# A change to a kernel

A Trainium2 kernel in raw Bass. Each change is traced through the code before it is run; then its result is given, and at the end why.

## The inputs

From the reference program:

~~~python
kernel_name = 'mk_adj_preln_d1_adj_r2_a1190a'
_drawn_inputs = setup_inputs
def setup_inputs(seed: int=0):
    np.random.seed(seed)
    _w = jnp.asarray
    def _rec_inputs():
        import jax
        import jax.numpy as jnp
        _gk = jax.random.key(seed)
        x = -0.0005207 + 1.001 * jax.random.normal(jax.random.fold_in(_gk, 1), (4096, 128), jnp.float32)
        _a = jax.random.bernoulli(jax.random.fold_in(_gk, 2), 0.00195312, (4096, 4096))
        _a = jnp.logical_or(_a, jnp.eye(4096, dtype=bool))
        _af = _a.astype(jnp.float32)
        _af = _af * jax.random.uniform(jax.random.fold_in(_gk, 3), (4096, 4096), jnp.float32, 0.05, 1)
        adj = _af
        return (x, adj)
    x, adj = _rec_inputs()
    def _L0_gnn_setup():
        import jax, jax.numpy as jnp
        import numpy as np
        D_IN = 128
        D_ATTN = 64
        STEPS = 2
        TOP_P = 0.9
        TAU = 1.0
        LN_EPS = 1e-05
        N_NODES = 4096
        def _top_p_attention(X, W1, W2, W3):
            q = X @ W1.T @ W2.T
            k = X @ W3.T
            logits = q @ k.T / TAU
            probs = jax.nn.softmax(logits, axis=-1)
            idx = jnp.argsort(-probs, axis=-1)
            sp = jnp.take_along_axis(probs, idx, axis=-1)
            cs = jnp.cumsum(sp, axis=-1)
            keep_sorted = cs - sp < TOP_P
            rows = jnp.arange(probs.shape[0])[:, None]
            mask = jnp.zeros(probs.shape, dtype=bool).at[rows, idx].set(keep_sorted)
            A = probs * mask
            return A / jnp.maximum(A.sum(-1, keepdims=True), 1e-12)
        key = jax.random.key(seed)
        ks = jax.random.split(key, 8)
        N, d, da, steps = (N_NODES, D_IN, D_ATTN, STEPS)
        X = jax.random.normal(ks[0], (N, d), dtype=jnp.float32)
        S = jax.random.uniform(ks[1], (N, N), dtype=jnp.float32)
        W1 = jax.random.normal(ks[2], (da, d), dtype=jnp.float32) / np.sqrt(d)
        W2 = jax.random.normal(ks[3], (da, da), dtype=jnp.float32) / np.sqrt(da)
        W3 = jax.random.normal(ks[4], (da, d), dtype=jnp.float32) / np.sqrt(d)
        U1 = jax.random.normal(ks[5], (steps, d, d), dtype=jnp.float32) / np.sqrt(d)
        U2 = jax.random.normal(ks[6], (steps, d, d), dtype=jnp.float32) / np.sqrt(d)
        ln_g = jnp.ones((d,), dtype=jnp.float32)
        ln_b = jnp.zeros((d,), dtype=jnp.float32)
        return {'X': X, 'S': S, 'W1': W1, 'W2': W2, 'W3': W3, 'U1': U1, 'U2': U2, 'ln_g': ln_g, 'ln_b': ln_b}
    _L0_gnn_all = _L0_gnn_setup()
    _L0_gnn_in = {k: v for k, v in _L0_gnn_all.items() if k in ('W1', 'W2', 'W3', 'U1', 'U2', 'ln_g', 'ln_b')}
    del _L0_gnn_all
    return {'x': x, 'adj': adj, 'L0_gnn_W1': _L0_gnn_in['W1'], 'L0_gnn_W2': _L0_gnn_in['W2'], 'L0_gnn_W3': _L0_gnn_in['W3'], 'L0_gnn_U1': _L0_gnn_in['U1'], 'L0_gnn_U2': _L0_gnn_in['U2'], 'L0_gnn_ln_g': _L0_gnn_in['ln_g'], 'L0_gnn_ln_b': _L0_gnn_in['ln_b']}
def setup_inputs(seed=0):
    import zlib
    import numpy as np
    out = dict(_drawn_inputs(seed))
    spreads = {'L0_gnn_ln_g': (1.0, 0.2), 'L0_gnn_ln_b': (0.0, 0.1)}
    factors = {}
    for name, (base, spread) in spreads.items():
        noise = np.random.default_rng([zlib.crc32(name.encode()), seed]).standard_normal(out[name].shape)
        drawn = base * np.exp(spread * noise) if base else spread * noise
        out[name] = jnp.asarray(drawn.astype(out[name].dtype))
    for name, factor in factors.items():
        out[name] = (out[name] * factor).astype(out[name].dtype)
    return out
~~~

## The kernel

This version passes the check below. Parts that the changes do not touch are left out, as marked.

~~~python
import math
from contextlib import ExitStack
import concourse.bass as bass
from concourse import mybir
F32 = mybir.dt.float32
BF16 = mybir.dt.bfloat16
I32 = mybir.dt.int32
U8 = mybir.dt.uint8
ALU = mybir.AluOpType
ACT = mybir.ActivationFunctionType
AX = mybir.AxisListType
P = 128
STEPS = 2
TOP_P = 0.9
LN_EPS = 1e-5
BANK = 512
BISECTIONS = 42
ROUND = 4e-6
EVALS = (1, 2)
GUESS = ((-14.8658, -0.6017, -0.04, -0.0704, 1.6025),
         (-12.0063, -0.1983, 0.487, -0.7893, 1.3023))
SAMPLE = 1024
AHEAD = (18.0, 17.0)
AHEAD_AGAIN = 14.0
SHRINK = 5.0
FEW = 30.0
PIECES = 16
ROUNDS = 6
def program(nc, x, adj, adj_t, w1, w2_t, w3_t, u1_t, u2_t, ln_g, ln_b, eye, out):
    N, D = x.shape
    DA = w1.shape[0]
    NT = N // P
    LN2 = math.log(2.0)
    LOG_NODES = math.log(N / math.sqrt(2 * math.pi))
    PAIRS = NT // 2
    CHUNK = 2 * BANK
    BUFS = 4
    NC = N // CHUNK
    NB = N // BANK
    JC = 4
    AB = 4
    AC = NT // JC
    FILLS = NT * NB + 2 * PAIRS
    xa_dram = nc.dram_tensor("xa_next", [N, D], F32, kind="Internal").ap()
    xf_dram = nc.dram_tensor("xf_next", [N, D], F32, kind="Internal").ap()
    z_dram = nc.dram_tensor("z_sum", [N, D], F32, kind="Internal").ap()
    def tiled(ap):
        return ap.rearrange("(t p) d -> p t d", p=P)
    with ExitStack() as ctx:
        def sb(name, shape, dt=F32):
            return ctx.enter_context(nc.sbuf_tensor(name, shape, dt))
        def sem(name):
            return ctx.enter_context(nc.semaphore(name))
        ps_logits = ctx.enter_context(nc.psum_tensor("ps_logits", [P, 2, CHUNK], F32))
        ps_turn = ctx.enter_context(nc.psum_tensor("ps_turn", [P, 2, BANK], F32))
        ps_att = ctx.enter_context(nc.psum_tensor("ps_att", [P, BANK], F32))
        ps_adj = ctx.enter_context(nc.psum_tensor("ps_adj", [P, BANK], F32))
        xa = sb("xa", [P, NT, D])
        xf = sb("xf", [P, NT, D])
        bufs = sb("bufs", [P, BUFS, N])
        probs_t = sb("probs_t", [P, NT, 2 * P])
        q_ab = sb("q_ab", [P, N], BF16)
        q_ac = sb("q_ac", [P, N], BF16)
        k_ab = sb("k_ab", [P, N], BF16)
        k_ba = sb("k_ba", [P, N], BF16)
        k_ca = sb("k_ca", [P, N], BF16)
        adj_buf = sb("adj_buf", [P, AB, JC, 2 * P])
        att_t = sb("att_t", [P, 2 * P])
        adj_out_t = sb("adj_out_t", [P, 2 * P])
        fin = sb("fin", [P, 2, 2, 2 * D])
        z_base = fin[:, 0, :, D:2 * D]
        z_pair = sb("z_pair", [P, 2, D])
        eye_sb = sb("eye_sb", [P, P])
        ones = sb("ones", [P, 1])
        zeros = sb("zeros", [P, 1])
        wq2 = sb("wq2", [D, 2, DA])
        wk2 = sb("wk2", [D, 2, DA])
        u_eye = sb("u_eye", [D, 2, 2 * D])
        u_last = sb("u_last", [D, 2, D])
        row_inv = sb("row_inv", [P, NT])
        kept_inv = sb("kept_inv", [P, NT])
        kept = sb("kept", [P, NT])
        chunk_max = sb("chunk_max", [P, NC])
        neg_max = sb("neg_max", [P, BUFS])
        stat = sb("stat", [P, 6, NT])
        s = sb("s", [P, 12])
        tests = sb("tests", [P, 12])
        flags = sb("flags", [P, 4])
        below = sb("below", [P, N])
        unused = sb("unused", [P, N], U8)
        w1_sb = below[0:DA, 0:D]
        w2t_sb = below[0:DA, D:D + DA]
        MOST = NT - 2
        z_most = bufs[:, 0, 0:MOST * D].rearrange("p (t d) -> p t d", d=D)
        adj_rows = xf[:].rearrange("p t d -> p (t d)")
        squares = bufs[:, 1, :].rearrange("p (t d) -> p t d", d=D)
        gain = q_ab[:, 0:2 * D].bitcast(F32)
        shift = q_ab[:, 2 * D:4 * D].bitcast(F32)
        small = sb("small", [P, 8 * PIECES])
        window = sb("window", [P, 8 * ROUNDS])
        window_sum = sb("window_sum", [P, 1 + 8 * ROUNDS])
        window_tmp = sb("window_tmp", [P, 8 * ROUNDS])
        bad = sb("bad", [P, 32])
        bad_t = sb("bad_t", [P, 32])
        bad_any = sb("bad_any", [P, 8])
        raw = sb("raw", [P, BUFS, 4])
        half_mass = sb("half_mass", [P, BUFS, 2])
        mass_of = sb("mass_of", [P, BUFS])
        expo = sb("expo", [P, BUFS, 4])
        point = sb("point", [P, BUFS, 4])
        top_of = sb("top_of", [P, BUFS])
        g = sb("g", [P, BUFS, 20])
        row_tmp = sb("row_tmp", [P, 2])
        row_sum = sb("row_sum", [P, NT])
        minus_one = sb("minus_one", [P, 1])
        halves = sb("halves", [P, 1])
        def build_tile(tile, tiles=2):
            return probs_t[:, tile:tile + tiles, :].rearrange("p a b -> p (a b)")
        x_t = [build_tile(2 * i) for i in range(2)]
        rest = [[build_tile(4 + 4 * i + 2 * w) for w in range(2)] for i in range(2)]
        part = [[[build_tile(12 + 6 * i + 3 * w + m, 1).bitcast(BF16) for m in range(3)] for w in range(2)]
                for i in range(2)]
        loaded_x = sem("loaded_x")
        loaded_w = sem("loaded_w")
        normed = sem("normed")
        squared = sem("squared")
        consts = sem("consts")
        wq_ready = sem("wq_ready")
        w_ready = sem("w_ready")
        xt_ready = sem("xt_ready")
        xt_copied = sem("xt_copied")
        qk_ready = sem("qk_ready")
        part1_ready = sem("part1_ready")
        part1_sub = sem("part1_sub")
        qk_split = sem("qk_split")
        part3_ready = sem("part3_ready")
        k_ba_placed = sem("k_ba_placed")
        k_ca_placed = sem("k_ca_placed")
        logits_ready = sem("logits_ready")
        logits_taken = sem("logits_taken")
        max_ready = sem("max_ready")
        exp_ready = sem("exp_ready")
        masked = sem("masked")
        kept_ready = sem("kept_ready")
        stats_ready = sem("stats_ready")
        guess_ready = sem("guess_ready")
        point_ready = sem("point_ready")
# ... lines 148 to 150 left out
        turn_full = sem("turn_full")
        turn_free = sem("turn_free")
        att_done = sem("att_done")
        att_copied = sem("att_copied")
        adj_done = sem("adj_done")
        adj_copied = sem("adj_copied")
        adj_loaded = [sem(f"adj_loaded{c}") for c in range(AB)]
        adj_used = sem("adj_used")
# ... lines 159 to 176 left out
        norm_parts = ((z_most, MOST, slice(0, MOST)), (z_pair[:], NT - MOST, slice(MOST, NT)))
        block = ctx.enter_context(nc.Block())
        def fill_of_turn(step, t):
            return FILLS * step + NB * t + 2 * max(0, (t - 1) // 2)
        def fill_of_finish(step, p):
            return fill_of_turn(step, min(2 * p + 2, NT - 1)) + NB
# ... lines 183 to 186 left out
        def moves(step, t):
            return EVALS[0] * t if step == 0 else EVALS[0] * NT + EVALS[1] * t
        def evals(step, t):
            return 2 * moves(step, t)
        STORES = 3
        def stored_before(step, p):
            return 16 * (STORES * p if step == 0 else STORES * PAIRS + p)
        @block.sync
        def _(sp):
# ... lines 196 to 205 left out
            def load_adj(step, p, chunks):
                n = AC * (PAIRS * step + p)
                for c in chunks:
                    src = adj_t[c * JC * P:(c + 1) * JC * P, bass.ts(p, 2 * P)].rearrange("(j q) i -> q j i", q=P)
                    if n + c >= AB:
                        sp.wait_ge(adj_used, n - AB + c + 1)
                    sp.dma_start(adj_buf[:, c % AB], src).then_inc(adj_loaded[c % AB], 16)
            def rows(ap, p):
                return tiled(ap)[:, bass.ts(p, 2), :]
            def store(step, p):
                sp.wait_ge(z_ready, PAIRS * step + p + 1)
                sp.dma_start(rows(z_dram, p), z_pair[:]).then_inc(stored, 16)
                if step == 0:
                    sp.dma_start(rows(xa_dram, p), fin[:, 0, :, D:2 * D]).then_inc(stored, 16)
                    sp.dma_start(rows(xf_dram, p), fin[:, 1, :, D:2 * D]).then_inc(stored, 16)
            def load_base(p):
                if p > 0:
                    sp.wait_ge(z_ready, PAIRS + p)
                sp.dma_start(z_base, rows(z_dram, p)).then_inc(z_base_loaded, 16)
            for step in range(STEPS):
                if step == 0:
                    load_adj(0, 0, range(AB))
                for p in range(PAIRS):
                    load_adj(step, p, range(AB, AC))
                    if p < PAIRS - 1:
                        load_adj(step, p + 1, range(AB))
                    if p > 0:
                        store(step, p - 1)
                    if step == 1:
                        load_base(p)
                if step == 0:
                    load_adj(1, 0, range(AB))
                    sp.wait_ge(stored, stored_before(0, PAIRS - 1))
                    sp.wait_ge(rows_summed, NT)
                    sp.dma_start(xf[:, 0:MOST, :], tiled(xf_dram)[:, 0:MOST, :]).then_inc(xf_most_loaded, 16)
                    sp.wait_ge(att_done, PAIRS)
                    sp.dma_start(xa[:, 0:MOST, :], tiled(xa_dram)[:, 0:MOST, :]).then_inc(xa_most_loaded, 16)
                    store(0, PAIRS - 1)
                    sp.wait_ge(stored, stored_before(1, 0))
                    sp.dma_start(xa[:, MOST:NT, :], tiled(xa_dram)[:, MOST:NT, :]).then_inc(xa_last_loaded, 16)
                    sp.dma_start(xf[:, MOST:NT, :], tiled(xf_dram)[:, MOST:NT, :]).then_inc(xf_last_loaded, 16)
            sp.wait_ge(adj_done, STEPS * PAIRS)
            sp.dma_start(xf[:], tiled(x)).then_inc(final_loaded, 16)
            sp.wait_ge(logits_ready, STEPS * NT * NC)
            sp.dma_start(gain, ln_g.unsqueeze(0).to_broadcast([P, D])).then_inc(final_loaded, 16)
            sp.dma_start(shift, ln_b.unsqueeze(0).to_broadcast([P, D])).then_inc(final_loaded, 16)
            sp.wait_ge(turn_full, fill_of_turn(1, NT - BUFS) + NB)
            sp.wait_ge(stored, stored_before(1, PAIRS - 1))
            sp.dma_start(z_most, tiled(z_dram)[:, 0:MOST, :]).then_inc(final_loaded, 16)
            for half, tiles in enumerate((slice(0, MOST), slice(MOST, NT))):
                sp.wait_ge(final_ready, half + 1)
                sp.dma_start(tiled(out)[:, tiles, :], xf[:, tiles, :]).then_inc(out_stored, 16)
            sp.wait_ge(out_stored, 32)
        @block.tensor
        def _(pe):
            pe.wait_ge(loaded_w, 16 * 11)
            for half in range(2):
                mm = pe.matmul(ps_att[:, half * DA:(half + 1) * DA], w1_sb, w2t_sb, start=True, stop=True)
            mm.then_inc(wq_ready, 1)
            def build_qk(step):
                for g in range(NB):
                    n = NB * step + g
                    if step == 0 and g == 0:
                        pe.wait_ge(normed, 1)
                        pe.wait_ge(w_ready, 1)
                    if step == 1 and g == 0:
                        pe.wait_ge(xa_most_loaded, 16)
                        pe.wait_ge(turn_free, FILLS)
                    if step == 1 and g == NB - 1:
                        pe.wait_ge(xa_last_loaded, 16)
                    turn_x(step, g)
                    if g > 0:
                        product(n - 1)
                product(NB * step + NB - 1)
            def turn_x(step, g):
                n = NB * step + g
                if n >= 2:
                    pe.wait_ge(xt_copied, n - 1)
                for j in range(BANK // P):
                    mm = pe.transpose(ps_turn[:, g % 2, j * P:(j + 1) * P], xa[:, 4 * g + j, :], eye_sb[:])
                mm.then_inc(xt_ready, 1)
            def product(n):
                pe.wait_ge(xt_copied, n + 1)
                if n >= 2:
                    pe.wait_ge(part1_sub, 2 * (n - 1))
                for w, weight in enumerate((wq2, wk2)):
                    mm = pe.matmul(ps_logits[:, n % 2, w * BANK:(w + 1) * BANK], weight[:].rearrange("p a b -> p (a b)"),
                                   x_t[n % 2], start=True, stop=True)
                mm.then_inc(qk_ready, 1)
            def logits_of(step, t, chunks=range(NC)):
                for c in chunks:
                    n = NC * NT * step + NC * t + c
                    if n >= 2:
                        pe.wait_ge(logits_taken, n - 1)
                    for b in range(2):
                        dst = ps_logits[:, c % 2, b * BANK:(b + 1) * BANK]
                        cols = slice((2 * c + b) * BANK, (2 * c + b + 1) * BANK)
                        for m, (q, k) in enumerate(((q_ab, k_ab), (q_ab, k_ba), (q_ac, k_ca))):
                            mm = pe.matmul(dst, q[:, bass.ts(t, P)], k[:, cols], start=(m == 0), stop=(m == 2))
                    mm.then_inc(logits_ready, 1)
            def turn(step, t):
                base = fill_of_turn(step, t)
                buf = t % BUFS
                pe.wait_ge(masked, NT * step + t + 1)
                for f in range(NB):
                    if base + f >= 2:
                        pe.wait_ge(turn_free, base + f - 1)
                    for j in range(BANK // P):
                        blk = BANK // P * f + j
                        mm = pe.transpose(ps_turn[:, f % 2, j * P:(j + 1) * P], bufs[:, buf, blk * P:(blk + 1) * P],
                                          eye_sb[:])
                    mm.then_inc(turn_full, 1)
            def att_product(step, p, tiles):
                if 0 in tiles:
                    pe.wait_ge(turn_free, fill_of_turn(step, 2 * p + 1) + NB)
                    if PAIRS * step + p > 0:
                        pe.wait_ge(att_copied, PAIRS * step + p)
                for j in tiles:
                    mm = pe.matmul(ps_att[:, 0:2 * P], xa[:, j, :], probs_t[:, j, :], start=(j == 0), stop=(j == NT - 1))
                if NT - 1 in tiles:
                    mm.then_inc(att_done, 1)
            def adj_product(step, p, chunks):
                n = PAIRS * step + p
                xf_in = xa if step == 0 else xf
                for c in chunks:
                    if c == 0 and n > 0:
                        pe.wait_ge(adj_copied, n)
                    pe.wait_ge(adj_loaded[c % AB], (n * (AC // AB) + c // AB + 1) * 16)
                    for j in range(JC):
                        mm = pe.matmul(ps_adj[:, 0:2 * P], xf_in[:, JC * c + j, :], adj_buf[:, c % AB, j, :],
                                       start=(c == 0 and j == 0), stop=False, skip_group_check=True)
                    mm.then_inc(adj_used, 1)
                if AC - 1 not in chunks:
                    return
                for tile in range(2):
                    mm = pe.matmul(ps_adj[:, tile * P:(tile + 1) * P], xf_in[:, 2 * p + tile, :], eye_sb[:], start=False,
                                   stop=(tile == 1), skip_group_check=True)
                mm.then_inc(adj_done, 1)
            def finish(step, p):
                n = PAIRS * step + p
                base = fill_of_finish(step, p)
                width = 2 * D if step == 0 else D
                for b, (src, ready) in enumerate(((att_t, att_copied), (adj_out_t, adj_copied))):
                    pe.wait_ge(ready, n + 1)
                    pe.wait_ge(turn_free, base + b - 1)
                    for tile in range(2):
                        mm = pe.matmul(ps_turn[:, b, tile * 2 * D:tile * 2 * D + width], src[:, tile * P:(tile + 1) * P],
                                       (u_eye if step == 0 else u_last)[:, b, :], start=True, stop=True)
                    mm.then_inc(turn_full, 1)
            for step in range(STEPS):
                build_qk(step)
                pe.wait_ge(qk_split, NB * (step + 1))
                pe.wait_ge(k_ca_placed, NB * (step + 1))
                pe.wait_ge(k_ba_placed, NB * (step + 1))
                for t in range(3):
                    logits_of(step, t)
                if step == 1:
                    pe.wait_ge(xf_most_loaded, 16)
                    pe.wait_ge(xf_last_loaded, 16)
                for t in range(NT + 1):
                    p, odd = t // 2, t % 2
                    ahead = t + 3 < NT
                    if t > 0:
                        turn(step, t - 1)
                    if ahead:
                        logits_of(step, t + 3, range(0, 2))
                    if odd:
                        adj_product(step, p, range(0, AC // 2))
                    elif p > 0:
                        att_product(step, p - 1, range(0, NT // 2))
                    if ahead:
                        logits_of(step, t + 3, range(2, NC))
                    if odd:
                        adj_product(step, p, range(AC // 2, AC))
                        if p > 0:
                            finish(step, p - 1)
                    elif p > 0:
                        att_product(step, p - 1, range(NT // 2, NT))
                finish(step, PAIRS - 1)
        @block.scalar
        def _(act):
            def load_rows(t):
                if t > 0:
                    act.wait_ge(rows_summed, t)
                act.dma_start(adj_rows, adj[t * P:(t + 1) * P, :]).then_inc(rows_loaded, 16)
            def sum_rows(t):
                act.wait_ge(rows_loaded, 16 * (t + 1))
                act.activation(adj_rows, adj_rows, ACT.Copy, accum_out=row_sum[:, t:t + 1]).then_inc(rows_summed, 1)
            load_rows(0)
            act.wait_ge(squared, 1)
            act.activation(bufs[:, 0, :], xa[:].rearrange("p t d -> p (t d)"), ACT.Square).then_inc(squared, 1)
            act.wait_ge(squared, 3)
            act.activation(stat[:, 3, :], stat[:, 2, :], ACT.Sqrt).then_inc(squared, 1)
            act.wait_ge(wq_ready, 1)
            act.activation(wq2[:].rearrange("p a b -> p (a b)"), ps_att[:, 0:2 * DA], ACT.Copy).then_inc(w_ready, 1)
            def build_qk(step):
                first, end = NB * step, NB * (step + 1)
                lo, hi = slice(0, DA), slice(DA, 2 * DA)
                take_x(first)
                for n in range(first, end):
                    if n + 1 < end:
                        take_x(n + 1)
                    i = n % 2
                    act.wait_ge(qk_ready, n + 1)
                    if n >= 2:
                        act.wait_ge(qk_split, n - 1)
                        act.wait_ge(k_ca_placed, n - 1)
                        act.wait_ge(k_ba_placed, n - 1)
                    for w in range(2):
                        act.activation(part[i][w][0], ps_logits[:, i, w * BANK:(w + 1) * BANK], ACT.Copy)\
                            .then_inc(part1_ready, 1)
                    for w in range(2):
                        act.wait_ge(part1_sub, 2 * n + w + 1)
                        act.activation(part[i][w][1], rest[i][w], ACT.Copy).then_inc(part1_ready, 1)
                    act.wait_ge(part1_ready, 4 * n + 4)
                    cols = slice((n - first) * BANK, (n - first + 1) * BANK)
                    act.activation(k_ba[lo, cols], part[i][1][1][lo, :], ACT.Copy)
                    act.activation(k_ba[hi, cols], part[i][1][0][hi, :], ACT.Copy).then_inc(k_ba_placed, 1)
            def take_x(n):
                act.wait_ge(xt_ready, n + 1)
                if n >= 2:
                    act.wait_ge(qk_ready, n - 1)
                act.activation(x_t[n % 2], ps_turn[:, n % 2, :], ACT.Copy).then_inc(xt_copied, 1)
            def sample(step, t):
                n, buf = NT * step + t, t % BUFS
                sampled = unused[:, 0:SAMPLE]
                act.wait_ge(max_ready, n + 1)
                if step == 0 and t >= 1:
                    act.wait_ge(eval_ready, evals(step, t))
                if step == 1:
                    act.wait_ge(eval_ready, evals(step, max(t - 1, 0)) + (2 if t > 0 else 0))
                act.activation(sampled, bufs[:, buf, 0:SAMPLE], ACT.Copy, accum_out=raw[:, buf, 0:1])\
                    .then_inc(stats_ready, 1)
                act.wait_ge(stats_ready, 2 * n + 1)
                act.activation(sampled, bufs[:, buf, 0:SAMPLE], ACT.Square, bias=neg_max[:, buf:buf + 1],
                               accum_out=raw[:, buf, 1:2]).then_inc(stats_ready, 1)
                act.wait_ge(stats_ready, 2 * n + 2)
            def exp_of(step, t):
                buf = t % BUFS
                for half in range(2):
                    cols = slice(half * (N // 2), (half + 1) * (N // 2))
                    act.activation(bufs[:, buf, cols], bufs[:, buf, cols], ACT.Exp, bias=neg_max[:, buf:buf + 1],
                                   accum_out=half_mass[:, buf, half:half + 1]).then_inc(exp_ready, 1)
            def measure(step, t, m):
                n, buf = moves(step, t) + m, t % BUFS
                act.wait_ge(guess_ready, guess_count[step, t, m])
                act.activation(point[:, buf, 0:1], expo[:, buf, 0:1], ACT.Exp).then_inc(point_ready, 1)
                act.wait_ge(point_ready, n + 1)
                act.wait_ge(exp_ready, 2 * (NT * step + t + 1))
                act.wait_ge(eval_ready, 2 * n)
                act.activation(unused[:], bufs[:, buf, :], ACT.Relu, scale=-1.0, bias=point[:, buf, 0:1],
                               accum_out=raw[:, buf, 2:3]).then_inc(eval_ready, 1)
                act.wait_ge(density_ready, n + 1)
                act.activation(point[:, buf, 1:4], expo[:, buf, 1:4], ACT.Exp).then_inc(nodes_ready, 1)
                act.wait_ge(eval_ready, 2 * n + 1)
                act.activation(unused[:], bufs[:, buf, :], ACT.Sign, scale=-1.0, bias=point[:, buf, 0:1],
                               accum_out=raw[:, buf, 3:4]).then_inc(eval_ready, 1)
            def take_turned(step, t):
                base, par = fill_of_turn(step, t), t % 2
                for f in range(NB):
                    act.wait_ge(turn_full, base + f + 1)
                    act.activation(probs_t[:, 4 * f:4 * f + 4, par * P:(par + 1) * P],
                                   ps_turn[:, f % 2, :].rearrange("p (j i) -> p j i", i=P),
                                   ACT.Copy).then_inc(turn_free, 1)
            def copy_adj(step, p):
                n = PAIRS * step + p
                act.wait_ge(adj_done, n + 1)
                if n > 0:
                    act.wait_ge(turn_full, fill_of_finish(step, p - 1) + 2 if p > 0 else FILLS * step)
                act.activation(adj_out_t[:], ps_adj[:, 0:2 * P], ACT.Copy).then_inc(adj_copied, 1)
            def copy_att(step, p):
                n = PAIRS * step + p
                act.wait_ge(att_done, n + 1)
                act.activation(att_t[:], ps_att[:, 0:2 * P], ACT.Copy).then_inc(att_copied, 1)
            def take_finished(step, p, b):
                width = 2 * D if step == 0 else D
                base = fill_of_finish(step, p)
                act.wait_ge(turn_full, base + b + 1)
                if b == 0:
                    act.wait_ge(kept_ready, PAIRS * step + p + 1)
                    if PAIRS * step + p > 0:
                        act.wait_ge(stored, stored_before(step, p))
                        act.wait_ge(z_ready, PAIRS * step + p)
                elif step == 0:
                    act.wait_ge(row_inv_ready, p + 1)
                inv = kept_inv if b == 0 else row_inv
                for tile in range(2):
                    last = act.activation(fin[:, b, tile, 0:width], ps_turn[:, b, tile * 2 * D:tile * 2 * D + width],
                                          ACT.Copy, scale=inv[:, bass.ds(2 * p + tile, 1)])
                    last.then_inc(fin_ready, 1)
                act.drain().then_inc(turn_free, 1)
            def square(half):
                act.wait_ge(final_stat, 4 * half + 1)
                z, _, tiles = norm_parts[half]
                act.activation(squares[:, tiles, :], z, ACT.Square).then_inc(final_stat, 1)
            def root(half):
                act.wait_ge(final_stat, 4 * half + 3)
                tiles = norm_parts[half][2]
                act.activation(stat[:, 3, tiles], stat[:, 2, tiles], ACT.Sqrt).then_inc(final_stat, 1)
            for step in range(STEPS):
                build_qk(step)
                act.wait_ge(qk_split, NB * (step + 1))
                act.wait_ge(k_ca_placed, NB * (step + 1))
                act.wait_ge(k_ba_placed, NB * (step + 1))
                for t in range(2):
                    sample(step, t)
                    exp_of(step, t)
                    if t == 0:
                        measure(step, 0, 0)
                if step == 1:
                    measure(step, 0, 1)
                    measure(step, 1, 0)
                for t in range(NT):
                    p, odd = t // 2, t % 2
                    if t > 0:
                        if step == 0:
                            load_rows(t)
                        take_turned(step, t - 1)
                    if not odd and p > 0:
                        copy_adj(step, p - 1)
                    if odd and p > 0:
                        copy_att(step, p - 1)
                    if step == 0 and t + 1 < NT:
                        measure(step, t + 1, 0)
                    if t + 2 < NT:
                        sample(step, t + 2)
                        exp_of(step, t + 2)
                    if step == 0:
                        sum_rows(t)
                    if step == 1 and t + 1 < NT:
                        measure(step, t + 1, 1)
                    if step == 1 and t + 2 < NT:
                        measure(step, t + 2, 0)
                    if odd and p > 0:
                        take_finished(step, p - 1, 0)
                        take_finished(step, p - 1, 1)
                copy_adj(step, PAIRS - 1)
                take_turned(step, NT - 1)
                if step == 1:
                    square(0)
                copy_att(step, PAIRS - 1)
                take_finished(step, PAIRS - 1, 0)
                take_finished(step, PAIRS - 1, 1)
            root(0)
            square(1)
            root(1)
        @block.gpsimd
        def _(pool):
            pool.memset(ones[:], 1.0).then_inc(consts, 1)
            pool.memset(zeros[:], 0.0).then_inc(consts, 1)
            pool.memset(minus_one[:], -1.0).then_inc(consts, 1)
            pool.memset(halves[:], -0.5).then_inc(consts, 1)
            pool.wait_ge(consts, 4)
            def add_z(step, p):
                n = PAIRS * step + p
                restart()
                pool.wait_ge(fin_ready, 4 * (n + 1))
                if n > 0:
                    pool.wait_ge(stored, stored_before(step, p))
                link(pool.tensor_tensor(z_pair[:], fin[:, 0, :, 0:D], fin[:, 1, :, 0:D], ALU.add))
                if step == 0:
                    pool.tensor_tensor(z_pair[:], z_pair[:], xa[:, bass.ts(p, 2), :], ALU.add).then_inc(z_ready, 1)
                else:
                    pool.wait_ge(z_base_loaded, (p + 1) * 16)
                    pool.tensor_tensor(z_pair[:], z_pair[:], z_base, ALU.add).then_inc(z_ready, 1)
            links = [0]
            def link(ins):
                links[0] += 1
                ins.then_inc(pool_seq, 1)
                pool.wait_ge(pool_seq, links[0])
            def beside(ins):
                links[0] += 1
                ins.then_inc(pool_seq, 1)
            def restart():
                pool.sem_clear(pool_seq)
                links[0] = 0
            mul, add, sub, low, high = ALU.mult, ALU.add, ALU.subtract, ALU.min, ALU.max
            def density(par):
                mean, inv_var, base, tilt, qi, q = (g[:, par, i:i + 1] for i in range(6))
                x, log_n, minus_x_log_n, minus_log_n = (expo[:, par, i:i + 1] for i in range(4))
                link(pool.tensor_scalar(qi, x, mean, inv_var, sub, mul))
                link(pool.tensor_scalar(q, x, mean, qi, sub, mul))
                link(pool.tensor_scalar(q, q, -0.5, base, mul, add))
                link(pool.tensor_scalar(log_n, q, 0.0, None, high))
                link(pool.tensor_scalar(minus_log_n, log_n, -1.0, None, mul))
                link(pool.tensor_scalar(minus_x_log_n, minus_log_n, x, None, sub))
                pool.sem_inc(density_ready, 1)
                link(pool.tensor_scalar(tilt, qi, 0.5, -0.5, mul, add))
            def first_guess(step, t):
                n, par = NT * step + t, t % BUFS
                mean, inv_var, base, log_var, _, var, most = (g[:, par, i:i + 1] for i in range(7))
                mass, x = mass_of[:, par:par + 1], expo[:, par, 0:1]
                w = GUESS[step]
# ... lines 599 to 602 left out
                link(pool.tensor_scalar(mean, raw[:, par, 0:1], 1.0 / SAMPLE, neg_max[:, par:par + 1], mul, add))
                link(pool.tensor_scalar(base, mean, mean, None, mul))
                link(pool.tensor_scalar(var, var, 1.0 / SAMPLE, base, mul, sub))
                link(pool.tensor_scalar(var, var, 1e-6, None, high))
                link(pool.tensor_copy(log_var, var.bitcast(I32)))
                link(pool.tensor_scalar(log_var, log_var, log_scale, log_shift, mul, add))
                link(pool.tensor_scalar(base, log_var, -0.5, LOG_NODES, mul, add))
                link(pool.tensor_scalar(most, mean, w[1], w[0] + w[4] * log_shift, mul, add))
                link(pool.tensor_scalar(most, var, w[2], most, mul, add))
# ... lines 612 to 620 left out
            def next_guess(step, t, m):
                par = t % BUFS
                last = m == EVALS[step] - 1
                n = moves(step, t) + m
                tilt, most, slope, offset, x0, n0, sign0, move, scale, grown, few, twice = (
# ... lines 626 to 631 left out
                link(pool.tensor_tensor(slope, inv_n, halves[:], mul))
                link(pool.tensor_scalar(offset, inv_n, (AHEAD[step] if last else 0.0) - N / 2.0, None, mul))
                if last:
                    link(pool.tensor_scalar(twice, nodes, 2.0, None, mul))
                if m > 0:
# ... lines 637 to 647 left out
                link(pool.tensor_tensor(move, sign, slope, mul))
                if last:
                    link(pool.tensor_scalar(move, move, offset, None, add))
                    (beside if m > 0 else link)(pool.tensor_scalar(few, move, twice, sign, mul, add))
# ... lines 652 to 664 left out
                link(pool.tensor_scalar(move, move, grown, 0.9, mul, low))
                if not last:
                    link(pool.tensor_scalar(x, move, -0.9, x, high, add))
                    pool.sem_inc(guess_ready, 1)
# ... lines 669 to 676 left out
            def place_k(step):
                lo, hi = slice(0, DA), slice(DA, 2 * DA)
                for g in range(NB):
                    n = NB * step + g
                    cols = slice(g * BANK, (g + 1) * BANK)
                    parts = part[n % 2][1]
                    pool.wait_ge(part3_ready, n + 1)
                    pool.tensor_copy(k_ca[lo, cols], parts[2][lo, :])
                    pool.tensor_copy(k_ca[hi, cols], parts[0][hi, :]).then_inc(k_ca_placed, 1)
# ... lines 686 to 717 left out
        def _(dve):
            chain = [0]
            def link(ins):
                chain[0] += 1
                ins.then_inc(dve_seq, 1)
                dve.wait_ge(dve_seq, chain[0])
            def restart():
                dve.sem_clear(dve_seq)
                chain[0] = 0
            def spread(v):
                return v.unsqueeze(2).to_broadcast([P, NT, D])
# ... lines 729 to 735 left out
            dve.wait_ge(squared, 2)
            link(dve.tensor_reduce(stat[:, 0, :], bufs[:, 0, :].rearrange("p (t d) -> p t d", d=D), AX.X, ALU.add))
            dve.tensor_scalar(stat[:, 2, :], stat[:, 0, :], 1.0 / D, LN_EPS, ALU.mult, ALU.add).then_inc(squared, 1)
            dve.wait_ge(squared, 4)
# ... lines 740 to 742 left out
            def build_qk(step):
                lo, hi = slice(0, DA), slice(DA, 2 * DA)
                for g in range(NB):
                    n = NB * step + g
                    i = n % 2
                    cols = slice(g * BANK, (g + 1) * BANK)
                    for w in range(2):
                        dve.wait_ge(part1_ready, 4 * n + w + 1)
                        dve.tensor_tensor(rest[i][w], ps_logits[:, i, w * BANK:(w + 1) * BANK], part[i][w][0],
                                          ALU.subtract).then_inc(part1_sub, 1)
                    for w in (1, 0):
# ... lines 754 to 766 left out
            def take(step, t, c):
                n, buf = NT * step + t, t % BUFS
                dve.wait_ge(logits_ready, NC * n + c + 1)
                if c == 0 and n >= BUFS:
                    last = n - BUFS
                    dve.wait_ge(turn_full, fill_of_turn(last // NT, last % NT) + NB)
                if c == 0 and n > 0:
                    dve.wait_ge(max_ready, n)
                dve.tensor_scalar(bufs[:, buf, c * CHUNK:(c + 1) * CHUNK], ps_logits[:, c % 2, :], 1.0, None,
                                  ALU.mult, ALU.max, accum_out=chunk_max[:, c:c + 1]).then_inc(logits_taken, 1)
            def maximum(step, t):
                n, buf = NT * step + t, t % BUFS
                dve.wait_ge(logits_taken, NC * n + NC)
                dve.tensor_reduce(neg_max[:, buf:buf + 1], chunk_max[:], AX.X, ALU.max, negate=True)\
                    .then_inc(max_ready, 1)
            assert NC == 4
# ... lines 783 to 789 left out
            def all_bad(other=lambda: None):
                link(dve.transpose(bad_t[:], bad[:]))
                link(dve.tensor_reduce(bad_any[:, 0:1], bad_t[:], AX.X, ALU.max))
                for quad in range(1, 4):
                    chain[0] += 1
                    dve.tensor_copy(bad_any[0:1, quad:1 + quad], bad_any[32 * quad:32 * quad + 1, 0:1]).then_inc(dve_seq, 1)
                dve.wait_ge(dve_seq, chain[0])
                chain[0] += 1
                dve.tensor_reduce(bad_any[0:1, 5:6], bad_any[0:1, 0:4], AX.X, ALU.max).then_inc(dve_seq, 1)
                other()
                dve.wait_ge(dve_seq, chain[0])
                return dve.value_load(bad_any[0:1, 5:6].bitcast(I32))
            def window_cut(e, par, between=lambda: None):
                total, top = mass_of[:, par:par + 1], top_of[:, par:par + 1]
                link(dve.scalar_tensor_tensor(out=below[:], in0=e, scalar=top, in1=e, op0=is_le, op1=mul, accum_out=tail))
                link(dve.tensor_scalar(lack, total, TOP_P - 1.0, tail, mul, add))
                width = N // PIECES
                for i in range(PIECES):
                    chain[0] += 1
                    dve.max(small[:, 8 * i:8 * i + 8], below[:, i * width:(i + 1) * width]).then_inc(dve_seq, 1)
                chain[0] += 2
                dve.tensor_scalar(least, total, -ROUND, lack, mul, add).then_inc(dve_seq, 1)
# ... lines 812 to 831 left out
            def window_failed():
                link(dve.tensor_reduce(bad[:, 0:1], flags[:, 0:3], AX.X, ALU.max))
                link(dve.tensor_scalar(cut, cut_test, 1.0, None, mul))
                link(dve.scalar_tensor_tensor(out=window_tmp[:], in0=window[:], scalar=cut, in1=window[:], op0=is_gt,
                                              op1=mul, accum_out=over))
# ... lines 837 to 874 left out
            def drop_ties(e):
                link(dve.reciprocal(up, cut))
                link(dve.tensor_scalar(gate, lack, over, up, sub, mul))
                link(dve.tensor_scalar(gate, gate, 0.5, 1.0, ALU.max, add))
                link(dve.tensor_scalar(below[:], e, cut, None, ALU.is_equal))
                link(dve.tensor_tensor_scan(below[:], below[:], below[:], 0.0, add, ALU.max))
                link(dve.scalar_tensor_tensor(out=below[:], in0=below[:], scalar=gate, in1=e, op0=is_ge, op1=mul))
                link(dve.scalar_tensor_tensor(out=e, in0=below[:], scalar=cut, in1=e, op0=ALU.not_equal, op1=mul))
            def search(step, t):
                par = t % BUFS
                e = bufs[:, par, :]
                ahead = t + 3 < NT
                def take_two(c):
                    if ahead:
                        take(step, t + 3, c)
                        take(step, t + 3, c + 1)
# ... lines 891 to 930 left out
            def invert_rows(p):
                dve.wait_ge(rows_summed, 2 * p + 2)
                link(dve.tensor_scalar(row_tmp[:], row_sum[:, bass.ts(p, 2)], 1.0, None, ALU.add))
                dve.reciprocal(row_inv[:, bass.ts(p, 2)], row_tmp[:]).then_inc(row_inv_ready, 1)
# ... lines 935 to 946 left out
                def over_rows(v):
                    return v.unsqueeze(2).to_broadcast([P, n, D])
# ... lines 949 to 966 left out
def kernel(x, adj, L0_gnn_W1, L0_gnn_W2, L0_gnn_W3, L0_gnn_U1, L0_gnn_U2, L0_gnn_ln_g, L0_gnn_ln_b):
# ... lines 968 to 984 left out
    args = [nc.dram_tensor(n, a.shape, F32, kind="ExternalInput").ap() for n, a in arrays.items()]
    out = nc.dram_tensor("out", arrays["x"].shape, F32, kind="ExternalOutput").ap()
# ... lines 987 to 990 left out
~~~

## The check

Each version is built for the chip and then run in the instruction-level simulator with its race detector on. The run must end, and the outputs must be finite and agree with the reference within bounds. A version can fail by a data race, a semaphore race, a deadlock, NaN or inf, wrong values, a read of memory that it has not written, or a refusal by the build. The simulator fills memory that was never written with NaN and refuses most reads of bytes that still belong to an earlier tile.

## Change 1, to the kernel above

~~~diff
--- before.py
+++ after.py
@@ -35,6 +35,7 @@
     PAIRS = NT // 2
     CHUNK = 2 * BANK
     BUFS = 4
+    BANKS = 3
     NC = N // CHUNK
     NB = N // BANK
     JC = 4
@@ -52,9 +53,9 @@
         def sem(name):
             return ctx.enter_context(nc.semaphore(name))
         ps_logits = ctx.enter_context(nc.psum_tensor("ps_logits", [P, 2, CHUNK], F32))
-        ps_turn = ctx.enter_context(nc.psum_tensor("ps_turn", [P, 2, BANK], F32))
-        ps_att = ctx.enter_context(nc.psum_tensor("ps_att", [P, BANK], F32))
-        ps_adj = ctx.enter_context(nc.psum_tensor("ps_adj", [P, BANK], F32))
+        ps_turn = ctx.enter_context(nc.psum_tensor("ps_turn", [P, BANKS, BANK], F32))
+        ps_out = ctx.enter_context(nc.psum_tensor("ps_out", [P, BANK], F32))
+        ps_att, ps_adj = ps_out[:, 0:2 * P], ps_out[:, 2 * P:4 * P]
         xa = sb("xa", [P, NT, D])
         xf = sb("xf", [P, NT, D])
         bufs = sb("bufs", [P, BUFS, N])
@@ -308,11 +309,11 @@
                 buf = t % BUFS
                 pe.wait_ge(masked, NT * step + t + 1)
                 for f in range(NB):
-                    if base + f >= 2:
-                        pe.wait_ge(turn_free, base + f - 1)
+                    if base + f >= BANKS:
+                        pe.wait_ge(turn_free, base + f - BANKS + 1)
                     for j in range(BANK // P):
                         blk = BANK // P * f + j
-                        mm = pe.transpose(ps_turn[:, f % 2, j * P:(j + 1) * P], bufs[:, buf, blk * P:(blk + 1) * P],
+                        mm = pe.transpose(ps_turn[:, (base + f) % BANKS, j * P:(j + 1) * P], bufs[:, buf, blk * P:(blk + 1) * P],
                                           eye_sb[:])
                     mm.then_inc(turn_full, 1)
             def att_product(step, p, tiles):
@@ -347,9 +348,9 @@
                 width = 2 * D if step == 0 else D
                 for b, (src, ready) in enumerate(((att_t, att_copied), (adj_out_t, adj_copied))):
                     pe.wait_ge(ready, n + 1)
-                    pe.wait_ge(turn_free, base + b - 1)
+                    pe.wait_ge(turn_free, base + b - BANKS + 1)
                     for tile in range(2):
-                        mm = pe.matmul(ps_turn[:, b, tile * 2 * D:tile * 2 * D + width], src[:, tile * P:(tile + 1) * P],
+                        mm = pe.matmul(ps_turn[:, (base + b) % BANKS, tile * 2 * D:tile * 2 * D + width], src[:, tile * P:(tile + 1) * P],
                                        (u_eye if step == 0 else u_last)[:, b, :], start=True, stop=True)
                     mm.then_inc(turn_full, 1)
             for step in range(STEPS):
@@ -465,7 +466,7 @@
                 for f in range(NB):
                     act.wait_ge(turn_full, base + f + 1)
                     act.activation(probs_t[:, 4 * f:4 * f + 4, par * P:(par + 1) * P],
-                                   ps_turn[:, f % 2, :].rearrange("p (j i) -> p j i", i=P),
+                                   ps_turn[:, (base + f) % BANKS, :].rearrange("p (j i) -> p j i", i=P),
                                    ACT.Copy).then_inc(turn_free, 1)
             def copy_adj(step, p):
                 n = PAIRS * step + p
@@ -490,7 +491,7 @@
                     act.wait_ge(row_inv_ready, p + 1)
                 inv = kept_inv if b == 0 else row_inv
                 for tile in range(2):
-                    last = act.activation(fin[:, b, tile, 0:width], ps_turn[:, b, tile * 2 * D:tile * 2 * D + width],
+                    last = act.activation(fin[:, b, tile, 0:width], ps_turn[:, (base + b) % BANKS, tile * 2 * D:tile * 2 * D + width],
                                           ACT.Copy, scale=inv[:, bass.ds(2 * p + tile, 1)])
                     last.then_inc(fin_ready, 1)
                 act.drain().then_inc(turn_free, 1)
~~~

### Trace

Step 1. The diff in order.
- `BANKS = 3` is a new constant.
- `ps_turn` grows from 2 to 3 slots of 512 fp32. `ps_att` and `ps_adj` stop being tensors and become columns 0:256 and 256:512 of one tensor, `ps_out`.
- `turn`: the wait becomes `turn_free >= base + f - BANKS + 1`, and the slot becomes `(base + f) % BANKS`.
- `finish`: the wait becomes `base + b - BANKS + 1`, and the slot becomes `(base + b) % BANKS`.
- `take_turned` and `take_finished` read slots by the same formula.

Step 2. PSUM space. `ps_logits` is 2 x 1024 x 4 = 8192 B, `ps_turn` is 3 x 2048 = 6144 B, and `ps_out` is 2048 B. The sum is 16384 B, which is exactly 8 banks. Each slot of `ps_turn` fills one bank, and `ps_out` is one bank. Space closes.

Step 3. Are the uses of the new names legal? `ps_att[:, half * DA:(half + 1) * DA]` covers columns 0:64 and 64:128, inside 256. `ps_att[:, 0:2 * P]` and `ps_adj[:, 0:2 * P]` take all 256 columns of each slice. `ps_adj[:, tile * P:(tile + 1) * P]` stays inside too. Slicing an access pattern again is used elsewhere, as with `adj_rows`.

Step 4. Do fill numbers match on both sides? FILLS = 32*8 + 32 = 288. In step 0, turn 0 has base 0, fills 0..7, slots 0,1,2,0,1,2,0,1. Turn 1 has base 8 and starts in slot 2. Turn 2 has base 16, fills 16..23. `finish(0, 0)` has base fill_of_turn(2)+8 = 24, fills 24 and 25, slots 0 and 1. Turn 3 has base 24 + 2 = 26, slot 2. A middle trip, turn 16: base 128 + 14 = 142, slot 1. At the end, turn 31 has base 248 + 30 = 278, fills to 285; `finish(0, 15)` takes 286 and 287. Step 1 begins at 288, slot 0. The sequence is contiguous, and both engines use the same `base`.

Step 5. Is the relaxed wait enough? Fill F reuses the slot of F-3, whose read makes `turn_free` equal F-2. The wait is F - 3 + 1 = F-2. Fill 3 waits for 1; fills 0..2 wait for nothing. In `finish`, base 24 with b = 0 waits for 22. All are exact. The increment of a `take_finished` comes from `act.drain()`, after both reads.

Step 6. `turn_x` still uses `ps_turn[:, g % 2, ...]`. In step 1 it waits for `turn_free >= FILLS`, so all 288 reads are over. The first fills of turn 0 follow `masked`, which depends on logits, which follow `qk_split` and so the copies of every transposed x block. The mixed indexing closes there.

Step 7. Did the old, stronger wait protect anything else? `att_product` waits separately for `turn_free >= fill_of_turn(step, 2 * p + 1) + NB`. `take_turned` rewrites `probs_t` only after the `turn_full` of a later turn, which PE completes after the att matmuls in program order. `att_t` is rewritten after `take_finished` has seen its `turn_full`. No dependency is lost, and waits only became weaker, so no cycle arises.

Step 8. Do the two accumulation groups in `ps_out` interleave? The Trainium skill's PSUM page states that `first_mm` clears the written bits of the whole 2 KiB bank in the quadrants written, not data. At odd t PE opens and closes the adj group (32 x-products, then two eye products). At even t it opens and closes the att group, j = 0..31. The logits calls in between target other banks. PE never has both groups open, so each start bit clears only finished bits, and stored sums survive.

Step 9. What orders a read of one half against a write of the other? Take t = 2, step 0. PE: `turn(0, 1)`, `logits_of(0, 5, range(0, 2))`, `att_product(0, 0, range(0, 16))`. The last waits for `turn_free >= 8 + 8 = 16`; for n = 0 there is no `att_copied` wait. ACT at t = 2: `take_turned(0, 1)`, whose eighth activation raises `turn_free` to 16, then `copy_adj(0, 0)`, which waits for `adj_done >= 1`, already raised at PE t = 1. So the increment that releases PE to write `ps_out[:, 0:256]` comes just before ACT reads `ps_out[:, 256:512]`. PE does not wait for `adj_copied` there. Its first such wait is `adj_copied >= 1` in `adj_product(0, 1)` at t = 3.

Step 10. Could the logits in between order them? They wait for `logits_taken`, raised by DVE. `take` waits for `logits_ready`, `turn_full` and `max_ready`, none raised by `copy_adj`. The calls inside `search` are partly left out, but no printed edge leads from `copy_adj(0, 0)` to PE before t = 3.

Step 11. The mirror case at t = 3. PE runs `adj_product(0, 1)` after `adj_copied >= 1`, writing columns 256:512. ACT runs `take_turned(0, 2)`, then `copy_att(0, 0)`, reading columns 0:256 after `att_done >= 1`. Nothing makes PE wait for `att_copied >= 1` before the adj matmuls; that wait first stands in `finish(0, 0)`, after them. A second unordered pair, repeated for most pairs.

Step 12. Do disjoint columns save it? The PSUM page says a TensorE write and a ScalarE read of one bank and quadrant at the same time collide, even at disjoint columns; it raises an error and returns wrong read data. Before the change, the two results had separate banks. All 128 partitions are used by both, so quadrants do not separate them.

Step 13. The tail: `copy_adj(step, 15)` precedes `take_turned(step, 31)` on ACT, and `att_product(step, 15)` waits for the latter, so that pair is ordered. The earlier pairs are not.

Step 14. Weighing. The rotation over three slots, the space and the written bits hold. The fault is the shared bank: the first unordered pair is `att_product(0, 0)` against `copy_adj(0, 0)`, followed by `adj_product(0, 1)` against `copy_att(0, 0)`. No value fault is expected if the accesses miss each other in time, since the bytes are disjoint. The forecast is a data race in the form of a PSUM bank conflict; the remaining doubt is whether the accesses meet or the detector looks at the bank as a whole.

Verdict before the run: it fails with a data race (chance of passing: 14 in 100).

### Result

The version failed with a data race.

~~~text
PsumBankConflict: PSUM bank conflict (core 0): PE WRITE(ps_out) and the earlier Activation READ(ps_out) both use PSUM bank 7, partitions 0-31, and nothing orders them: the earlier instruction is Activation instruction #109 and engine PE is only synchronized with Activation instructions through #108.
Prior Instruction I-8239 : ACT Activation wait:S[adj_done]>=1 out=[dt.float32@adj_out_t_set:[[256, 128], [1, 256]]] in=[dt.float32@ps_out_set+256:[[512, 128], [1, 256]], 0, 1, 0] func=ActivationFunctionType.Copy  update:S[adj_copied]++1
Current Instruction I-1070 :  PE Matmult wait:S[turn_free]>=16 out=[dt.float32@ps_out_set:[[512, 128], [1, 256]]] in=[dt.float32@probs_t_set:[[8192, 128], [1, 256]], dt.float32@xa_set:[[4096, 128], [1, 128]]] start_tensor_calc=True stop_tensor_calc=False tile_size=(128, 128) tile_position=(0, 0) 
~~~

## Trying a fix

Step 9 found this fault. PE's wait `turn_free >= 16` covers Activation through #108, while #109 is `copy_adj(0, 0)`, reading `ps_out` at +256 in bank 7. `att_product` needs `adj_copied >= n + 1`; step 11's mirror pair needs `att_copied >= n` in `adj_product`.

~~~diff
--- before.py
+++ after.py
@@ -320,4 +320,5 @@
                 if 0 in tiles:
                     pe.wait_ge(turn_free, fill_of_turn(step, 2 * p + 1) + NB)
+                    pe.wait_ge(adj_copied, PAIRS * step + p + 1)
                     if PAIRS * step + p > 0:
                         pe.wait_ge(att_copied, PAIRS * step + p)
@@ -332,4 +333,5 @@
                     if c == 0 and n > 0:
                         pe.wait_ge(adj_copied, n)
+                        pe.wait_ge(att_copied, n)
                     pe.wait_ge(adj_loaded[c % AB], (n * (AC // AB) + c // AB + 1) * 16)
                     for j in range(JC):
~~~

Each group in `ps_out` now starts only after the copy of the other half. The risk is a deadlock. `copy_adj(step, p)` needs `adj_done` and the fills of `finish(step, p - 1)`, both issued earlier by PE; `copy_att(step, p - 1)` needs `att_done` and turn 2p, also issued. The latter now precedes logits chunks 2 and 3 of tile 2p + 4, which no printed wait before that copy requires. Left-out lines leave a small doubt. Chance of passing: 90 in 100.

The patched version passed the check.

The run confirms that the pair is ordered and no deadlock appears; the patched version was not run on a chip. It cures the fault: both products wait for the copy of the other half. Given up is the overlap of a product with that copy, wherever the code did not already order the two, as it did in the tail pair of step 13. The older waits, `att_copied` in `att_product` and `adj_copied` in `adj_product`, stay but are now redundant by PE's order. The `att_copied` hunk was not run alone.

## Why change 1 failed

The Trainium skill's PSUM page gives the rule: two engines may not use one bank and quadrant at the same time, even in disjoint columns. Before the change, `ps_att` and `ps_adj` were separate tensors in separate banks, so each product needed to wait only for the copy of its own result. On a chip an overlap raises `PSUM_COLLISION` and mostly corrupts the read; whether these two meet in time is not run.

The trace in hindsight. Step 9 decided it. One supporting remark is false: step 3 says that slicing an access pattern again is used "as with `adj_rows`", but `adj_rows` is rearranged and then used whole; a real instance is `part[i][1][1][lo, :]`. The conclusion there stands. The recounted fills (24, 26, 142, 278, 286, 288) and 16384 B hold. Step 10 leaned partly on left-out lines of `search`; the message confirms that no edge from there orders `copy_adj(0, 0)` before the first matmul of `att_product(0, 0)`. The result settles the doubt of step 14 about the detector: it goes by bank and partitions, not by columns, and reports the pair because nothing orders it. The second pair, in step 11, was real by the code but not reported; the patched version orders it with the added `att_copied` wait.

To carry over. When two PSUM tensors in separate banks are merged into one bank, check that every access of one engine to one half is ordered against every access of another engine to the other half in the same quadrant, reads and writes alike, because disjoint columns do not separate them.
